# A change to a kernel

A Trainium2 kernel in raw Bass. Each change is traced through the code before it is run; then its result is given, and at the end why.

## The inputs

The reference program's inputs, by name, type and shape:

~~~text
x: float32 [8, 256, 512]
cond_2048: float32 [8, 512]
L0_cond_W_emb: float32 [512, 1024]
L0_cond_b_emb: float32 [1024]
L0_cond_g_norm: float32 [512]
L0_cond_W_qkv: float32 [512, 1536]
L0_cond_g_q: float32 [32]
L0_cond_g_k: float32 [32]
L0_cond_W_out: float32 [512, 512]
L1_cond_Wq: float32 [16, 256, 16]
L1_cond_Wk: float32 [16, 256, 16]
L1_cond_Wv: float32 [16, 256, 16]
L1_cond_Wo: float32 [256, 256]
~~~

## The kernel

This version passes the check below. Parts that the changes do not touch are left out, as marked.

~~~python
import concourse.bass as bass
from concourse import mybir
from contextlib import ExitStack
B, N, D, H, HD = 8, 256, 512, 16, 32
P = 128
NT = N // P
KC = D // P
G = 4
NG = H // G
NP = H // 2
S1, DK = 512, 16
ET, QT = N // P, S1 // P
SHIFT_ROW = 3 * HD
PAIR = 7 * HD
ODD = 3 * HD
# ... lines 16 to 38 left out
def at(batch, per_batch, more):
    return batch * per_batch + more
def wait(eng, sem, value):
    if not isinstance(value, int) or value > 0:
        eng.wait_ge(sem, value)
# ... lines 44 to 48 left out
def build(nc, x, cond, W_emb, b_emb, g_norm, W_qkv, g_q, g_k, W_out, L1_Wq, L1_Wk, L1_Wv, L1_Wo, out):
    ctx = ExitStack()
    with ctx:
# ... lines 52 to 61 left out
        gain_bc = sb("gain_bc", [P, HD])
# ... lines 63 to 69 left out
        wo1 = sb("wo1", [2 * DK, N])[:]
        staging = ExitStack()
        wo1_in = sb("wo1_in", [2 * DK, H, N], F32, staging)
        w1_in = sb("w1_in", [P, 3, ET, DK], F32, staging)
        gq_bc = sb("gq_bc", [P, HD], F32, staging)
        gk_bc = sb("gk_bc", [P, HD], F32, staging)
# ... lines 76 to 81 left out
        qk_split = sb("qk_split", [P, 2, NT, H, 3 * HD], F32R)
        q_stack = sb("q_stack", [SHIFT_ROW + 1, H, N], F32R)
        k_stack = sb("k_stack", [SHIFT_ROW + 1, H, N], F32R)
        qk_raw = sb("qk_raw", [P, NT, 2, D])
        o_hi = sb("o_hi", [P, NG, N], F32R)
        o_lo = sb("o_lo", [P, NG, N], F32R)
        v_raw = sb("v_raw", [P, NT, D])
        e = [sb(f"e{k}", [P, NT, N]) for k in range(2)]
        head_ms = sb("head_ms", [P, 4, H])
        head_y = sb("head_y", [P, 4, H])
        head_t = sb("head_t", [P, H])
        x_in = sb("x_in", [P, NT, D])
        x_ms = sb("x_ms", [P, NT])
        x_y = sb("x_y", [P, NT])
        x_t = sb("x_t", [P, NT])
        xn_T = sb("xn_T", [P, KC, N])
        squares = [xn_T[:, 2 * k:2 * k + 2].rearrange("p c n -> p (c n)") for k in range(2)]
        xn_hi = sb("xn_hi", [P, KC, N], F32R)
        xn_lo = sb("xn_lo", [P, KC, N], F32R)
        v_pad = sb("v_pad", [P, NT, NP, PAIR])
        maxima = sb("maxima", [P, 2, NT, H // 2])
        shift_T = [sb(f"shift_T{k}", [H, P], F32R) for k in range(2)]
        o_n = [sb(f"o_n{k}", [P, N]) for k in range(2)]
        ident_zero = o_n[0][:, 0:P]
        x1 = sb("x1", [P, NT, D])
        mask_bc = sb("mask_bc", [P, S1])
        pad_bias = sb("pad_bias", [P, S1])
        q1 = sb("q1", [96, S1], F32R)[:]
        k1 = sb("k1", [96, S1], F32R)[:]
        head1_T = sb("head1_T", [2 * DK, S1])[:]
        kv1 = sb("kv1", [112, S1])
        sums1 = kv1[0:4 * DK]
        v1 = sb("v1", [P, QT, P], F32R)
        e1 = [sb(f"e1_{k}", [P, S1]) for k in range(2)]
        min1 = sb("min1", [P, QT])
        e1_hi = sb("e1_hi", [P, QT, P], F32R)
        e1_lo = sb("e1_lo", [P, QT, P], F32R)
# ... lines 119 to 126 stand in the diff
        s_wqkv = [sem(f"s_wqkv{k}") for k in range(KC)]
        s_x, s_resid, s_mask, s_out = map(sem, ["s_x", "s_resid", "s_mask", "s_out"])
        s_shift = [sem(f"s_shift{k}") for k in range(2)]
        s_const, s_ident, s_condT, s_condT_sb, s_mod_ps, s_mod_b, s_mod, s_wsplit, s_w1sb, s_wo1sb, s_gain = map(
            sem, ["s_const", "s_ident", "s_condT", "s_condT_sb", "s_mod_ps", "s_mod_b", "s_mod", "s_wsplit",
                  "s_w1sb", "s_wo1sb", "s_gain"])
        s_whi, s_ones, s_wdiag = sem("s_whi"), sem("s_ones"), sem("s_wdiag")
        p_xT, p_qkv, p_stack, p_max, p_maxT, p_logit, p_o, p_wout = map(
            sem, ["p_xT", "p_qkv", "p_stack", "p_max", "p_maxT", "p_logit", "p_o", "p_wout"])
        p_proj1, p_vT, p_score1, p_eT, p_o1, p_out1 = map(
            sem, ["p_proj1", "p_vT", "p_score1", "p_eT", "p_o1", "p_out1"])
        a_xms, a_xln, a_xy, a_xnT, a_raw, a_sq, a_ln, a_y, a_v, a_hi, a_stack, a_e, a_ohi = map(
            sem, ["a_xms", "a_xln", "a_xy", "a_xnT", "a_raw", "a_sq", "a_ln", "a_y", "a_v", "a_hi",
                  "a_stack", "a_e", "a_ohi"])
        a_oln, a_oy = map(sem, ["a_oln", "a_oy"])
        a_q1, a_vT, a_v1, a_e1, a_e1hi, a_sums = map(sem, ["a_q1", "a_vT", "a_v1", "a_e1", "a_e1hi", "a_sums"])
        v_xn, v_x, v_ms, v_nt, v_y, v_qkn, v_stack, v_max, v_shift, v_oy, v_o, v_x1 = map(
            sem, ["v_xn", "v_x", "v_ms", "v_nt", "v_y", "v_qkn", "v_stack", "v_max", "v_shift", "v_oy", "v_o",
                  "v_x1"])
        v_q1, v_k1, v_v1, v_score1, v_e1lo, v_head1, v_x2 = map(
            sem, ["v_q1", "v_k1", "v_v1", "v_score1", "v_e1lo", "v_head1", "v_x2"])
        g_mod, g_xhi, g_xlo, g_kgain, g_split, g_olo = map(
            sem, ["g_mod", "g_xhi", "g_xlo", "g_kgain", "g_split", "g_olo"])
        g_vpad = sem("g_vpad")
# ... lines 151 to 166 left out
        def _(sp):
            sp.dma_start(cond_in[:], cond).then_inc(s_cond, 16)
            sp.dma_start(rows_in[0:8, :], b_emb.rearrange("(c p) -> c p", p=P)).then_inc(s_rows, 16)
            sp.dma_start(rows_in[8:12, :], g_norm.rearrange("(c p) -> c p", p=P)).then_inc(s_rows, 16)
            w_emb_v = W_emb.rearrange("(c p) n -> p c n", p=P)
            def load_x(n):
                if not isinstance(n, int) or n > 0:
                    sp.wait_ge(p_xT, at(n, 2, 0))
                settle(sp, passed_sp, n)
                sp.dma_start(x_in[:], x[n].rearrange("(t p) d -> p t d", p=P)).then_inc(s_x, 16)
            def load_weights():
                for c in range(KC):
                    sp.dma_start(w_emb_in[:, c], w_emb_v[:, c]).then_inc(s_wemb, 16)
                w_qkv_v = W_qkv.rearrange("(c p) n -> p c n", p=P)
                for c in range(KC):
                    sp.dma_start(w_qkv_in[:, c], w_qkv_v[:, c]).then_inc(s_wqkv[c], 16)
                sp.dma_start(gq_bc[:], g_q.partition_broadcast(P)).then_inc(s_gains, 16)
                sp.dma_start(gk_bc[:], g_k.partition_broadcast(P)).then_inc(s_gains, 16)
                sp.dma_start(w_out_in[:], W_out.rearrange("(c p) n -> p c n", p=P)).then_inc(s_wout, 16)
                for k in range(2):
                    sp.dma_start(wo1_in[k * DK:(k + 1) * DK],
                                 L1_Wo.rearrange("(j i) n -> i j n", i=DK)).then_inc(s_wo1, 16)
                for k, w in enumerate((L1_Wq, L1_Wk, L1_Wv)):
                    sp.dma_start(w1_in[:, k], w[1].rearrange("(e p) d -> p e d", p=P)).then_inc(s_w1, 16)
            def shift_rows(half, batch):
                wait(sp, v_shift, at(batch, 2, half + 1))
                settle(sp, passed_sp, batch)
                h0 = half * (H // 2)
                wait(sp, p_logit, at(batch, H, -(H // 2)) if half == 0 else at(batch, H, 0))
                settle(sp, passed_sp, batch)
                for t in range(NT):
                    sp.dma_start(
                        f32(q_stack[SHIFT_ROW:SHIFT_ROW + 1, h0:h0 + H // 2, t * P:(t + 1) * P]),
                        f32(shift_T[half][t * (H // 2):(t + 1) * (H // 2), :]),
                    ).then_inc(s_shift[half], 16)
            def step(r, l, b, f, n):
                if n is not None:
                    load_x(n)
# ... lines 205 to 211 stand in the diff
                    wait(sp, g_pad, at(l, 1, 0))
                    settle(sp, passed_sp, l)
                    sp.dma_start(mask_bc[:], cond[l].partition_broadcast(P)).then_inc(s_mask, 16)
                if r is not None:
                    sp.wait_ge(v_x2, at(r, 2, 2))
                    settle(sp, passed_sp, r)
                    sp.dma_start(out[r].rearrange("(t p) d -> p t d", p=P), x1[:]).then_inc(s_out, 16)
                if l is not None:
                    wait(sp, s_out, at(l, 16, 0))
                    settle(sp, passed_sp, l)
                    sp.dma_start(x1[:], x[l].rearrange("(t p) d -> p t d", p=P)).then_inc(s_resid, 16)
                if b is not None:
                    shift_rows(1, b)
                if f is not None:
                    shift_rows(0, f)
            steps(sp, step)
            sp.wait_ge(s_out, 16 * B)
        @block.gpsimd
        def _(pool):
# ... lines 231 to 239 left out
            for k in (2, 6):
                g.memset(v_pad[:, :, :, k * HD:(k + 1) * HD], 1.0).then_inc(s_const, 1)
            def copy(dst, src):
                return g.tensor_scalar(dst, src, 1.0, 0.0, ALU.mult, ALU.add)
            def gains():
                pool.wait_ge(s_gains, 32)
                g.tensor_tensor(gain_bc[:], gq_bc[:], gk_bc[:], ALU.mult).then_inc(s_gain, 1)
                pool.wait_ge(s_gain, 1)
                g.tensor_scalar(gain_bc[:], gain_bc[:], HD ** -0.5, 0.0, ALU.mult, ALU.add).then_inc(s_gain, 1)
# ... lines 249 to 253 left out
            def layer1_weights():
                pool.wait_ge(s_w1, 48)
                for k in range(3):
                    g.tensor_copy(wq1[:, :, 32 * k:32 * k + DK], w1_in[:, 0]).then_inc(s_w1sb, 1)
                    g.tensor_copy(wk1[:, :, 32 * k:32 * k + DK], w1_in[:, 1]).then_inc(s_w1sb, 1)
                g.tensor_copy(wq1[:, :, 96:96 + DK], w1_in[:, 2]).then_inc(s_w1sb, 1)
            def modulation(n):
                wait(pool, a_xnT, at(n, 4, 0))
# ... lines 262 to 273 left out
            def v_place(f, part):
                pool.wait_ge(a_v, at(f, 2, 2))
                settle(pool, passed_pool, f)
                wait(pool, p_o, at(f, H, -4) if part == 0 else at(f, H, 0))
                settle(pool, passed_pool, f)
                pairs = slice(0, 6) if part == 0 else slice(6, NP)
                for t in range(NT):
                    src = v_raw[:, t].rearrange("p (m k d) -> p m k d", k=2, d=HD)
                    for k in range(2):
                        ins = copy(v_pad[:, t, pairs, 4 * k * HD:(4 * k + 1) * HD], src[:, pairs, k])
                ins.then_inc(g_vpad, 1)
            def k_gain(f, t):
                pool.wait_ge(a_sq, at(f, 4, 2 * t + 2))
                k = qk_raw[:, t, 1].rearrange("p (h d) -> p h d", d=HD)
                gain = gain_bc[:].unsqueeze(1).to_broadcast([P, H, HD])
                g.tensor_tensor(k, k, gain, ALU.mult).then_inc(g_kgain, 1)
            def split(f, j):
                t, k = j // 2, j % 2
                dst = qk_split[:, k, t]
                val = qk_raw[:, t, k].rearrange("p (h d) -> p h d", d=HD)
                lo, again = (1, 2) if k == 0 else (2, 1)
                pool.wait_ge(a_hi, at(f, 4, j + 1))
                g.tensor_tensor(dst[:, :, lo * HD:(lo + 1) * HD], val, f32(dst[:, :, 0:HD]),
                                ALU.subtract).then_inc(g_split, 1)
                copy(dst[:, :, again * HD:(again + 1) * HD], f32(dst[:, :, 0:HD])).then_inc(g_split, 1)
# ... lines 299 to 301 left out
            def mask_bias(l):
                pool.wait_ge(s_mask, at(l, 16, 16))
                settle(pool, passed_pool, l)
                wait(pool, v_score1, at(l, 4, 0))
                settle(pool, passed_pool, l)
                g.tensor_scalar(pad_bias[:], mask_bc[:], -1.0, 1.0, ALU.mult, ALU.add).then_inc(g_pad0, 1)
                pool.wait_ge(g_pad0, at(l, 1, 1))
                settle(pool, passed_pool, l)
                g.tensor_scalar(pad_bias[:], pad_bias[:], NEG, 0.0, ALU.mult, ALU.add).then_inc(g_pad, 1)
# ... lines 311 to 317 left out
            def step(r, l, b, f, n):
# ... lines 319 to 323 left out
                for s in range(H):
# ... lines 325 to 346 left out
        def _(act):
# ... lines 348 to 357 left out
            def x_squares(n, t):
                act.wait_ge(s_x, at(n, 16, 16))
                wait(act, v_x, at(n, 2, 0))
                wait(act, v_ms, at(n, 4, 0))
                a.activation(xn_T[:, 2 * t:2 * t + 2].rearrange("p c n -> p (c n)"), x_in[:, t], ACT.Square,
                             scale=D ** -0.5, accum_out=x_ms[:, t:t + 1]).then_inc(a_xms, 1)
            def x_rsqrt(n):
                act.wait_ge(a_xms, at(n, 2, 2))
                wait(act, v_x, at(n, 2, 0))
                a.activation(x_y[:], x_ms[:], ACT.Ln, bias=eps_col[:]).then_inc(a_xln, 1)
                act.wait_ge(a_xln, at(n, 1, 1))
                a.activation(x_y[:], x_y[:], ACT.Exp, scale=-0.5).then_inc(a_xy, 1)
            def modulate(n, j):
                act.wait_ge(g_mod, at(n, 1, 1))
                act.wait_ge(p_xT, at(n, 2, j + 1))
                for c in (2 * j, 2 * j + 1):
                    a.activation(xn_T[:, c], ps_a[:, (c % 2) * N:(c % 2 + 1) * N], ACT.Identity,
                                 scale=mod_cur[:, c:c + 1], bias=mod_cur[:, KC + c:KC + c + 1]).then_inc(a_xnT, 1)
            def qk_out(f, j):
                t, k = j // 2, j % 2
                act.wait_ge(p_qkv, at(f, 6, j + 1))
                wait(act, g_split, at(f, 8, 0))
                a.activation(qk_raw[:, t, k], ps_a[:], ACT.Copy).then_inc(a_raw, 1)
            def qk_square(f, j):
# ... lines 382 to 387 left out
                a.activation(squares[j % 2], qk_raw[:, t, k], ACT.Square, scale=HD ** -0.5).then_inc(a_sq, 1)
            def qk_rsqrt(f, j):
                act.wait_ge(v_ms, at(f, 4, j + 1))
                wait(act, v_qkn, at(f, 4, 0))
                a.activation(head_y[:, j], head_ms[:, j], ACT.Ln, bias=eps_col[:]).then_inc(a_ln, 1)
                act.wait_ge(a_ln, at(f, 4, j + 1))
                a.activation(head_y[:, j], head_y[:, j], ACT.Exp, scale=-0.5).then_inc(a_y, 1)
            def qk_hi(f, j):
                t, k = j // 2, j % 2
                act.wait_ge(v_qkn, at(f, 4, j + 1))
                wait(act, p_stack, at(f, 4 * NG, 0))
                a.activation(qk_split[:, k, t, :, 0:HD], qk_raw[:, t, k].rearrange("p (h d) -> p h d", d=HD),
                             ACT.Copy).then_inc(a_hi, 1)
            def v_out(f, t):
                act.wait_ge(p_qkv, at(f, 6, 5 + t))
                wait(act, g_vpad, at(f, 2, 0))
                a.activation(v_raw[:, t], ps_a[:], ACT.Copy).then_inc(a_v, 1)
            def stack_out(f, j, ps):
                grp, k, t = j // 4, j // 2 % 2, j % 2
                dst = (q_stack, k_stack)[k]
                act.wait_ge(p_stack, at(f, 4 * NG, j + 1))
                a.activation(dst[0:SHIFT_ROW, grp * G:(grp + 1) * G, t * P:(t + 1) * P],
# ... lines 410 to 416 stand in the diff
                grp, k = pair // 2, pair % 2
# ... lines 418 to 424 stand in the diff
                act.wait_ge(v_o, at(b, NP, 2 * grp + 2))
                wait(act, p_wout, at(b, 2, 0))
                a.activation(o_hi[:, grp], o_n[grp % 2][:], ACT.Copy).then_inc(a_ohi, 1)
            def q1_out(l):
                act.wait_ge(p_proj1, at(l, 2, 1))
                wait(act, p_score1, at(l, 4, 0))
                a.activation(q1, ps_c[0:96, :], ACT.Copy, scale=-(DK ** -0.5)).then_inc(a_q1, 1)
                wait(act, p_vT, at(l, 1, 0))
                a.activation(kv1[96:112], ps_c[96:112, :], ACT.Copy).then_inc(a_vT, 1)
            def v1_hi(l):
                act.wait_ge(p_vT, at(l, 1, 1))
                wait(act, p_o1, at(l, 4, 0))
                a.activation(v1[:, :, 0:DK], ps_c[:, 0:QT * DK].rearrange("p (t d) -> p t d", d=DK),
                             ACT.Copy).then_inc(a_v1, 1)
            def exp1(l, q):
                act.wait_ge(v_score1, at(l, 4, q + 1))
                a.activation(e1[q % 2][:], e1[q % 2][:], ACT.Exp, scale=-1.0,
                             bias=min1[:, q:q + 1]).then_inc(a_e1, 1)
            def e1_hi_out(l, q):
                act.wait_ge(p_eT, at(l, 4, q + 1))
                wait(act, p_o1, at(l, 4, q))
                a.activation(e1_hi[:].rearrange("p t n -> p (t n)"), ps_b[:], ACT.Copy).then_inc(a_e1hi, 1)
            def sums1_out(l, q):
                act.wait_ge(p_o1, at(l, 4, q + 1))
                if q == 0:
                    act.wait_ge(g_k1lo, at(l, 1, 1))
                a.activation(sums1[:, q * P:(q + 1) * P], ps_c[0:4 * DK, 0:P], ACT.Copy).then_inc(a_sums, 1)
            def step(r, l, b, f, n):
                if n is not None and isinstance(n, int) and n == 0:
                    x_squares(n, 0)
                    x_squares(n, 1)
                    x_rsqrt(n)
                    weights_hi()
                if f is not None and isinstance(f, int) and f == 0:
                    wout_hi_part()
                for s in range(H):
                    if b is not None:
# ... lines 462 to 467 stand in the diff
                        sums1_out(l, PV1_SLOTS[s])
                    if f is not None and QKV_SLOTS.get(s, 9) < 4:
                        qk_out(f, QKV_SLOTS[s])
                    if f is not None and 4 <= QKV_SLOTS.get(s, 9) < 6:
                        v_out(f, QKV_SLOTS[s] - 4)
                    if b is not None and s in STACK3_SLOTS:
                        stack_out(b, STACK3_SLOTS[s][0], ps_b)
                    if f is not None and s in STACK_SLOTS:
                        stack_out(f, STACK_SLOTS[s][0], ps_a)
                    if l is not None:
                        if s == 8:
                            q1_out(l)
                        if s == 9:
                            v1_hi(l)
                        if s in E1T_SLOTS:
                            e1_hi_out(l, E1T_SLOTS[s])
                        if s - 1 in SCORE1_SLOTS:
                            exp1(l, SCORE1_SLOTS[s - 1])
                    if f is not None and s in NORM_SLOTS:
                        qk_rsqrt(f, NORM_SLOTS[s])
                    if f is not None and QKV_SLOTS.get(s, 9) < 4:
                        qk_square(f, QKV_SLOTS[s])
                    if l is not None and s == 1:
                        o_hi_part(l, NG - 1)
                    if f is not None and s in HI_SLOTS:
                        qk_hi(f, HI_SLOTS[s])
                    if b is not None and s in O_SPLIT_SLOTS:
                        o_hi_part(b, O_SPLIT_SLOTS[s])
                    if n is not None and not (isinstance(n, int) and n == 0):
                        if s in (6, 7):
                            x_squares(n, s - 6)
                        if s == 8:
# ... lines 500 to 507 stand in the diff
            v = nc.vector
            dve.wait_ge(s_condT, 1)
            v.tensor_copy(cond_T[:].rearrange("p b c -> p c b"),
                          ps_a[:, 0:KC * B].rearrange("p (c b) -> p c b", b=B)).then_inc(s_condT_sb, 1)
            v.tensor_copy(biasgain_T[:], ps_a[:, 64:76]).then_inc(s_condT_sb, 1)
            def all_modulations():
                dve.wait_ge(s_condT_sb, 2)
                dve.wait_ge(s_mod_ps, 1)
                v.tensor_tensor(mod_all[:].rearrange("p b c -> p c b"),
                                ps_b[:, 0:2 * KC * B].rearrange("p (c b) -> p c b", b=B),
                                biasgain_T[:, 0:8].unsqueeze(2).to_broadcast([P, 8, B]), ALU.add).then_inc(s_mod_b, 1)
                dve.wait_ge(s_mod_b, 1)
                v.tensor_scalar(mod_all[:, :, 0:KC], mod_all[:, :, 0:KC], 1.0, None, ALU.add).then_inc(s_mod, 1)
                dve.wait_ge(s_mod, 1)
                v.tensor_tensor(mod_all[:, :, 0:KC], mod_all[:, :, 0:KC],
                                biasgain_T[:, 8:12].unsqueeze(1).to_broadcast([P, B, KC]), ALU.mult).then_inc(s_mod, 1)
# ... lines 524 to 528 left out
            def more_weights():
# ... lines 530 to 535 left out
                v.memset(f32(k_stack[SHIFT_ROW:SHIFT_ROW + 1, :, :]), 1.0).then_inc(s_ones, 1)
                v.memset(f32(v1[:, :, 2 * DK:]), 1.0).then_inc(s_ones, 1)
            def newton(y, ms, t, count, seen):
                v.tensor_tensor(t, y, y, ALU.mult).then_inc(count, 1)
                dve.wait_ge(count, seen(1))
                v.scalar_tensor_tensor(out=t, in0=ms, scalar=EPS, in1=t, op0=ALU.add, op1=ALU.mult).then_inc(count, 1)
                dve.wait_ge(count, seen(2))
                v.tensor_scalar(t, t, -0.5, 1.5, ALU.mult, ALU.add).then_inc(count, 1)
                dve.wait_ge(count, seen(3))
                return v.tensor_tensor(y, y, t, ALU.mult)
            def x_normalise(n):
# ... lines 547 to 549 left out
                for t in range(NT):
                    v.tensor_scalar(x_in[:, t], x_in[:, t], x_y[:, t:t + 1], None, ALU.mult).then_inc(v_x, 1)
            def mean_squares(f, j):
                dve.wait_ge(a_sq, at(f, 4, j + 1))
                v.tensor_reduce(head_ms[:, j], squares[j % 2].rearrange("p (h d) -> p h d", d=HD),
                                AX.X, ALU.add).then_inc(v_ms, 1)
            def qk_norm(f, j):
                t, k = j // 2, j % 2
                dve.wait_ge(a_y, at(f, 4, j + 1))
                newton(head_y[:, j], head_ms[:, j], head_t[:], v_nt, lambda m: at(f, 12, 3 * j + m)).then_inc(v_y, 1)
                dve.wait_ge(v_y, at(f, 4, j + 1))
                dve.wait_ge(a_raw, at(f, 4, j + 1))
                if k == 1:
                    dve.wait_ge(g_kgain, at(f, 2, t + 1))
                val = qk_raw[:, t, k].rearrange("p (h d) -> p h d", d=HD)
                v.tensor_tensor(val, val, head_y[:, j].unsqueeze(2).to_broadcast([P, H, HD]),
                                ALU.mult).then_inc(v_qkn, 1)
            def stack_out(f, j, ps):
                grp, k, t = j // 4, j // 2 % 2, j % 2
                dst = (q_stack, k_stack)[k]
                dve.wait_ge(p_stack, at(f, 4 * NG, j + 1))
                v.tensor_copy(dst[0:SHIFT_ROW, grp * G:(grp + 1) * G, t * P:(t + 1) * P],
# ... lines 572 to 578 stand in the diff
                wait(dve, s_shift[half], at(batch, 32, 0))
                v.tensor_scalar(shift_T[half][:], (ps_a, ps_c)[half][0:H, 0:P], -1.0, None, ALU.mult).then_inc(v_shift, 1)
# ... lines 581 to 589 stand in the diff
                dve.wait_ge(v_oy, at(b, 2 * NP, 2 * pair + 2))
                v.scalar_tensor_tensor(out=o, in0=dens, scalar=2.0, in1=o, op0=ALU.add,
                                       op1=ALU.mult).then_inc(v_o, 1)
            def x1_out(l, t):
                dve.wait_ge(p_wout, at(l, 2, t + 1))
                dve.wait_ge(s_resid, at(l, 16, 16))
                v.tensor_tensor(x1[:, t], ps_c[:], x1[:, t], ALU.add).then_inc(v_x1, 1)
            def q1_lo(l):
                dve.wait_ge(a_q1, at(l, 1, 1))
                dve.wait_ge(a_vT, at(l, 1, 1))
                v.scalar_tensor_tensor(out=q1[32:64], in0=ps_c[32:64, :], scalar=-(DK ** -0.5),
                                       in1=f32(q1[32:64]), op0=ALU.mult, op1=ALU.subtract).then_inc(v_q1, 1)
# ... lines 602 to 608 stand in the diff
                v.tensor_tensor(v1[:, :, DK:2 * DK], ps_c[:, 0:QT * DK].rearrange("p (t d) -> p t d", d=DK),
                                f32(v1[:, :, 0:DK]), ALU.subtract).then_inc(v_v1, 1)
            def score1(l, q):
                dve.wait_ge(p_score1, at(l, 4, q + 1))
                dve.wait_ge(g_pad, at(l, 1, 1))
                wait(dve, p_eT, at(l, 4, q - 1) if q >= 2 else at(l, 4, 0))
                settle(dve, passed_dve, l)
                v.tensor_tensor_reduce(out=e1[q % 2][:], in0=ps_c[:], in1=pad_bias[:], scale=1.0, scalar=3e38,
                                       op0=ALU.add, op1=ALU.min, accum_out=min1[:, q:q + 1]).then_inc(v_score1, 1)
            def e1_lo_out(l, q):
# ... lines 619 to 632 stand in the diff
            def step(r, l, b, f, n):
                if n is not None and isinstance(n, int) and n == 0:
                    x_normalise(n)
                    all_modulations()
                    weights_lo()
                if f is not None and isinstance(f, int) and f == 0:
                    more_weights()
                for s in range(H):
                    if b is not None and s in MAX3_SLOTS:
# ... lines 642 to 653 stand in the diff
                        x2_out(r, 0)
                        x2_out(r, 1)
                    if l is not None:
                        if s == 8:
                            q1_lo(l)
                        if s == 9:
                            v1_lo(l)
                            k1_mask(l)
                        if s in E1T_SLOTS:
                            e1_lo_out(l, E1T_SLOTS[s])
                    for h in (MAX3_SLOTS.get(s, ())[1:] if b is not None else ()):
                        row_max(b, h)
                    for h in (MAX_SLOTS.get(s, ())[1:] if f is not None else ()):
# ... lines 667 to 682 stand in the diff
                        shift_out(f, 0)
            steps(dve, step)
        @block.tensor
        def _(pe):
            mm, tr = nc.tensor.matmul, nc.tensor.transpose
            pe.wait_ge(s_ident, 1)
            pe.wait_ge(s_cond, 16)
            pe.wait_ge(s_rows, 32)
            for c in range(KC):
                tr(ps_a[:, c * B:(c + 1) * B], cond_in[:, c * P:(c + 1) * P], ident[0:B, 0:B])
            tr(ps_a[:, 64:76], rows_in[0:12, :], ident[0:12, 0:12]).then_inc(s_condT, 1)
            def modulation_product():
                pe.wait_ge(s_condT_sb, 2)
                pe.wait_ge(s_wemb, 16 * KC)
                for m in range(2 * KC):
                    for c in range(KC):
                        ins = mm(ps_b[:, m * B:(m + 1) * B], w_emb_in[:, c, m * P:(m + 1) * P], cond_T[:, :, c],
                                 start=(c == 0), stop=(c == KC - 1))
                ins.then_inc(s_mod_ps, 1)
            def product3(ps, a_hi_, a_lo_, w_hi_, w_lo_, toks, cols, part):
                todo = [(a, w, c) for c in range(KC) for a, w in ((a_hi_, w_hi_), (a_lo_, w_hi_), (a_hi_, w_lo_))]
                half = len(todo) // 2
                for n in range(part * half, (part + 1) * half):
                    a, w, c = todo[n]
                    ins = mm(ps[:], a[:, c, toks], w[:, c, cols], start=(n == 0), stop=(n == len(todo) - 1))
                return ins
            freed = {"a": (s_condT_sb, 2), "b": (s_mod_b, 1), "c": None}
            def use(name, reader, value):
                if freed[name] is not None:
                    wait(pe, *freed[name])
                freed[name] = (reader, value)
                return {"a": ps_a, "b": ps_b, "c": ps_c}[name]
            def x_T(n, j):
                ps = use("a", a_xnT, at(n, 4, 2 * j + 2))
                pe.wait_ge(v_x, at(n, 2, 2))
                for c in range(2):
                    for t in range(NT):
                        ins = tr(ps[:, c * N + t * P:c * N + (t + 1) * P],
                                 x_in[:, t, (2 * j + c) * P:(2 * j + c + 1) * P], ident)
                ins.then_inc(p_xT, 1)
            def qkv_product(f, j, part):
# ... lines 724 to 728 left out
                ins = product3(ps_a, xn_hi, xn_lo, wqkv_hi, wqkv_lo, slice(t * P, (t + 1) * P),
                               slice(k * D, (k + 1) * D), part)
                if part == 1:
                    ins.then_inc(p_qkv, 1)
            def out_product(l, t, part):
                if part == 0:
                    use("c", v_x1, at(l, 2, t + 1))
                    pe.wait_ge(g_olo, at(l, NG, NG))
                ins = product3(ps_c, o_hi, o_lo, wout_hi, wout_lo, slice(t * P, (t + 1) * P), slice(0, D), part)
                if part == 1:
                    ins.then_inc(p_wout, 1)
            def stack(f, j):
                grp, k, t = j // 4, j // 2 % 2, j % 2
                name = ("ab", "ab", "aa", "bc")[grp][j % 2]
                ps = use(name, (a_stack, v_stack)[j % 2], at(f, 8, j // 2 + 1))
                pe.wait_ge(g_split, at(f, 8, 2 * (2 * t + k) + 2))
                for h in range(G):
                    ins = tr(ps[0:SHIFT_ROW, h * P:(h + 1) * P].bitcast(F32R), qk_split[:, k, t, grp * G + h, :],
# ... lines 747 to 757 stand in the diff
                ps = use("ac"[half], v_shift, at(batch, 2, half + 1))
                pe.wait_ge(v_max, at(batch, H, (half + 1) * (H // 2)))
                tr(ps[0:H, 0:P], maxima[:, half].rearrange("p t h -> p (t h)"), ident).then_inc(p_maxT, 1)
            def logits(b, h):
                wait(pe, a_e, at(b, H, h - 1))
                pe.wait_ge(s_shift[h // 8], at(b, 32, 32))
                for t in range(NT):
                    ins = mm(ps_logit[h % 2][:, t * N:(t + 1) * N], k_stack[:, h, t * P:(t + 1) * P],
                             q_stack[:, h, :], start=True, stop=True)
                ins.then_inc(p_logit, 1)
# ... lines 768 to 779 stand in the diff
                w, m = ((wq1, 112), (wk1, 96))[k]
                ps = use("c", (v_q1, v_k1)[k], at(l, 1, 1))
                pe.wait_ge(v_x1, at(l, 2, 2))
                for t in range(ET):
                    ins = mm(ps[0:m, :], w[:, t, :], x1[:, t, :], start=(t == 0), stop=(t == ET - 1))
                ins.then_inc(p_proj1, 1)
            def v1_T(l):
                ps = use("c", v_v1, at(l, 1, 1))
                pe.wait_ge(a_vT, at(l, 1, 1))
                settle(pe, passed_pe, l)
                for t in range(QT):
                    ins = tr(ps[:, t * DK:(t + 1) * DK], kv1[96:112, t * P:(t + 1) * P], ident[96:112, 96:112])
                ins.then_inc(p_vT, 1)
            def scores1(l, q):
                ps = use("c", v_score1, at(l, 4, q + 1))
                pe.wait_ge(v_q1, at(l, 1, 1))
                pe.wait_ge(g_k1lo, at(l, 1, 1))
                mm(ps[:], q1[:, q * P:(q + 1) * P], k1, start=True, stop=True).then_inc(p_score1, 1)
            def e1_transposes(l, q):
                ps = use("b", v_e1lo, at(l, 4, q + 1))
                pe.wait_ge(a_e1, at(l, 4, q + 1))
                for t in range(QT):
                    ins = tr(ps[:, t * P:(t + 1) * P], e1[q % 2][:, t * P:(t + 1) * P], ident)
                ins.then_inc(p_eT, 1)
            def weighted_v1(l, q):
                ps = use("c", a_sums, at(l, 4, q + 1))
                pe.wait_ge(v_e1lo, at(l, 4, q + 1))
                pe.wait_ge(v_v1, at(l, 1, 1))
                for t in range(QT):
                    mm(ps[:, 0:P], v1[:, t, :], e1_hi[:, t, :], start=(t == 0), stop=False)
                    ins = mm(ps[:, 0:P], v1[:, t, :], e1_lo[:, t, :], start=False, stop=(t == QT - 1))
# ... lines 811 to 817 stand in the diff
                    modulation_product()
                if b is not None:
                    freed["a"] = (v_shift, at(b, 2, 1))
                if r is not None:
                    freed["b"] = (v_e1lo, at(r, 4, 4))
                    freed["c"] = (a_sums, at(r, 4, 3))
                if f is not None and isinstance(f, int) and f == 0:
                    pe.wait_ge(s_wsplit, KC)
                if b is not None and isinstance(b, int) and b == 0:
                    pe.wait_ge(s_ones, 2)
                if l is not None and isinstance(l, int) and l == 0:
                    pe.wait_ge(s_wsplit, KC + 1)
                    pe.wait_ge(s_w1sb, 7)
                    pe.wait_ge(s_wo1sb, 1)
                for s in range(H):
                    def products(part):
                        if f is not None and s in QKV_SLOTS:
                            qkv_product(f, QKV_SLOTS[s], part)
                        if l is not None and s in WOUT_SLOTS:
                            out_product(l, WOUT_SLOTS[s], part)
                    def stacks(k):
                        if b is not None and s in STACK3_SLOTS:
                            stack(b, STACK3_SLOTS[s][k])
                        if f is not None and s in STACK_SLOTS:
                            stack(f, STACK_SLOTS[s][k])
                    def maxima_products(k):
                        for h in (MAX3_SLOTS.get(s, ())[k:k + 1] if b is not None else ()):
                            max_logits(b, h)
                        for h in (MAX_SLOTS.get(s, ())[k:k + 1] if f is not None else ()):
                            max_logits(f, h)
                    if r is not None and s == 0:
                        weighted_v1(r, 3)
                    if l is not None and s in PV1_SLOTS:
                        weighted_v1(l, PV1_SLOTS[s])
# ... lines 852 to 857 stand in the diff
                    if l is not None and s == 9:
# ... lines 859 to 868 stand in the diff
                    maxima_products(1)
                    if l is not None:
                        if s in PROJ1_SLOTS:
                            project1(l, PROJ1_SLOTS[s])
                        if s in SCORE1_SLOTS:
                            scores1(l, SCORE1_SLOTS[s])
                    stacks(1)
                    if s in MAX_T_SLOTS:
                        half = MAX_T_SLOTS[s]
                        batch = f if half == 0 else b
                        if batch is not None:
                            max_T(batch, half)
                    if n is not None and s in XT_SLOTS:
                        x_T(n, XT_SLOTS[s])
            steps(pe, step)
_INS = ['x', 'cond_2048', 'L0_cond_W_emb', 'L0_cond_b_emb', 'L0_cond_g_norm', 'L0_cond_W_qkv', 'L0_cond_g_q',
        'L0_cond_g_k', 'L0_cond_W_out', 'L1_cond_Wq', 'L1_cond_Wk', 'L1_cond_Wv', 'L1_cond_Wo']
_OUT = ((B, N, D), 'float32')
# ... lines 887 to 902 left out
~~~

## The check

Each version is built for the chip and then run in the instruction-level simulator with its race detector on. The run must end, and the outputs must be finite and agree with the reference within bounds. A version can fail by a data race, a semaphore race, a deadlock, NaN or inf, wrong values, a read of memory that it has not written, or a refusal by the build. The simulator fills memory that was never written with NaN and refuses most reads of bytes that still belong to an earlier tile. The race detector takes semaphore waits and drains, with what follows from them, as order. Queue order serves between TensorE's matmuls and transposes, except in the row-tile case below; on another engine it does not order a compute instruction's write after an earlier compute instruction's read, whatever the distance. It also counts as data races, when nothing orders them, two engines on one PSUM bank and 32-partition quadrant, reads included; two matmuls from different row tiles of one tiling mode into one bank and quadrant; and two Pool instructions in which different Q7 cores both read or both write the same 16 partitions, the cores being counted from each operand's start partition. A wait on an engine's compute instruction covers its earlier compute instructions. Most reads of SBUF or PSUM bytes last written under another tensor's name are refused, padding included.

## Change 1, to the kernel above

~~~diff
--- before.py
+++ after.py
@@ -119,8 +119,8 @@
         def bank(name):
             return ctx.enter_context(nc.psum_tensor(name, [P, 512], F32))
         ps_logit = [bank(f"ps_logit{k}") for k in range(2)]
-        ps_max = bank("ps_max")
-        ps_o = [bank(f"ps_o{k}") for k in range(2)]
+        ps_max = [bank(f"ps_max{k}") for k in range(2)]
+        ps_o = bank("ps_o")
         ps_a, ps_b, ps_c = bank("ps_a"), bank("ps_b"), bank("ps_c")
         s_cond, s_rows, s_wemb, s_wout, s_wo1, s_w1, s_gains = map(
             sem, ["s_cond", "s_rows", "s_wemb", "s_wout", "s_wo1", "s_w1", "s_gains"])
@@ -205,7 +205,7 @@
                     if isinstance(n, int) and n == 0:
                         load_weights()
                 if l is not None:
-                    wait(sp, v_head1, at(l, 3, 0))
+                    wait(sp, v_head1, at(l, 12, 0))
                     settle(sp, passed_sp, l)
                     wait(sp, v_k1, at(l, 1, 0))
                     settle(sp, passed_sp, l)
@@ -410,7 +410,7 @@
                              ps[0:SHIFT_ROW, :].rearrange("p (h n) -> p h n", h=G), ACT.Copy).then_inc(a_stack, 1)
             def exp(b, h):
                 act.wait_ge(p_logit, at(b, H, h + 1))
-                wait(act, p_o, at(b, H, h - 1) if h >= 2 else at(b, H, 0))
+                wait(act, p_o, at(b, H, h - 1))
                 a.activation(e[h % 2][:].rearrange("p t n -> p (t n)"), ps_logit[h % 2][:],
                              ACT.Exp).then_inc(a_e, 1)
             def o_reciprocal(b, pair):
@@ -418,7 +418,7 @@
                 act.wait_ge(p_o, at(b, H, 2 * pair + 2))
                 wait(act, g_olo, at(b, NG, grp - 1) if grp >= 2 else at(b, NG, 0))
                 o = o_n[grp % 2][k * 2 * HD:(k + 1) * 2 * HD, :]
-                a.activation(o, ps_o[pair % 2][2 * HD:4 * HD, 0:N], ACT.Ln).then_inc(a_oln, 1)
+                a.activation(o, ps_o[2 * HD:4 * HD, 0:N], ACT.Ln).then_inc(a_oln, 1)
                 act.wait_ge(a_oln, at(b, NP, pair + 1))
                 a.activation(o, o, ACT.Exp, scale=-1.0).then_inc(a_oy, 1)
             def o_hi_part(b, grp):
@@ -462,6 +462,8 @@
                         exp(b, s)
                     if s == 0 and l is not None:
                         o_reciprocal(l, NP - 1)
+                    if b is not None and s % 2 == 0 and s >= 2:
+                        o_reciprocal(b, s // 2 - 1)
                     if r is not None and s == 0:
                         sums1_out(r, 3)
                     if l is not None and s in PV1_SLOTS:
@@ -500,8 +502,6 @@
                             x_rsqrt(n)
                     if n is not None and s in XT_SLOTS:
                         modulate(n, XT_SLOTS[s])
-                    if b is not None and s % 2 == 0 and s >= 2:
-                        o_reciprocal(b, s // 2 - 1)
             steps(act, step)
         @block.vector
         def _(dve):
@@ -572,7 +572,7 @@
                               ps[0:SHIFT_ROW, :].rearrange("p (h n) -> p h n", h=G)).then_inc(v_stack, 1)
             def row_max(b, h):
                 dve.wait_ge(p_max, at(b, H, h + 1))
-                v.tensor_reduce(maxima[:, h // 8, :, h % 8], ps_max[:].rearrange("p (t n) -> p t n", t=NT),
+                v.tensor_reduce(maxima[:, h // 8, :, h % 8], ps_max[h % 2][:].rearrange("p (t n) -> p t n", t=NT),
                                 AX.X, ALU.max).then_inc(v_max, 1)
             def shift_out(batch, half):
                 dve.wait_ge(p_maxT, at(batch, 2, half + 1))
@@ -581,9 +581,8 @@
             def o_norm(b, pair):
                 grp, k = pair // 2, pair % 2
                 dve.wait_ge(a_oy, at(b, NP, pair + 1))
-                ps = ps_o[pair % 2]
                 o = o_n[grp % 2][k * 2 * HD:(k + 1) * 2 * HD, :]
-                sums, dens = ps[0:2 * HD, 0:N], ps[2 * HD:4 * HD, 0:N]
+                sums, dens = ps_o[0:2 * HD, 0:N], ps_o[2 * HD:4 * HD, 0:N]
                 v.scalar_tensor_tensor(out=dens, in0=dens, scalar=-1.0, in1=o, op0=ALU.mult,
                                        op1=ALU.mult).then_inc(v_oy, 1)
                 v.tensor_tensor(o, sums, o, ALU.mult).then_inc(v_oy, 1)
@@ -602,7 +601,7 @@
             def k1_mask(l):
                 dve.wait_ge(p_proj1, at(l, 2, 2))
                 dve.wait_ge(s_mask, at(l, 16, 16))
-                wait(dve, v_head1, at(l, 3, 0))
+                wait(dve, v_head1, at(l, 12, 0))
                 v.tensor_tensor(kv1[0:96], ps_c[0:96, :], mask_bc[0:96, :], ALU.mult).then_inc(v_k1, 1)
             def v1_lo(l):
                 dve.wait_ge(a_v1, at(l, 1, 1))
@@ -619,14 +618,16 @@
                 dve.wait_ge(a_e1hi, at(l, 4, q + 1))
                 v.tensor_tensor(e1_lo[:].rearrange("p t n -> p (t n)"), ps_b[:],
                                 f32(e1_hi[:]).rearrange("p t n -> p (t n)"), ALU.subtract).then_inc(v_e1lo, 1)
-            def head1_out(r):
-                dve.wait_ge(a_sums, at(r, 4, 4))
-                wait(dve, p_out1, at(r, 2, 0))
-                v.reciprocal(head1_T, sums1[2 * DK:4 * DK]).then_inc(v_head1, 1)
-                dve.wait_ge(v_head1, at(r, 3, 1))
-                v.tensor_tensor(head1_T, head1_T, sums1[0:2 * DK], ALU.mult).then_inc(v_head1, 1)
-                dve.wait_ge(v_head1, at(r, 3, 2))
-                v.tensor_tensor(head1_T, head1_T, mask_bc[0:2 * DK], ALU.mult).then_inc(v_head1, 1)
+            def head1_out(l, q):
+                cols = slice(q * P, (q + 1) * P)
+                dve.wait_ge(a_sums, at(l, 4, q + 1))
+                wait(dve, p_out1, at(l, 2, 0))
+                v.reciprocal(head1_T[:, cols], sums1[2 * DK:4 * DK, cols]).then_inc(v_head1, 1)
+                dve.wait_ge(v_head1, at(l, 12, 3 * q + 1))
+                v.tensor_tensor(head1_T[:, cols], head1_T[:, cols], sums1[0:2 * DK, cols], ALU.mult).then_inc(v_head1, 1)
+                dve.wait_ge(v_head1, at(l, 12, 3 * q + 2))
+                v.tensor_tensor(head1_T[:, cols], head1_T[:, cols], mask_bc[0:2 * DK, cols],
+                                ALU.mult).then_inc(v_head1, 1)
             def x2_out(r, t):
                 dve.wait_ge(p_out1, at(r, 2, t + 1))
                 v.tensor_tensor(x1[:, t], (ps_b, ps_c)[t][:], x1[:, t], ALU.add).then_inc(v_x2, 1)
@@ -642,12 +643,16 @@
                         row_max(b, MAX3_SLOTS[s][0])
                     if f is not None and s in MAX_SLOTS:
                         row_max(f, MAX_SLOTS[s][0])
+                    if l is not None and s == 0:
+                        o_norm(l, NP - 1)
+                    if b is not None and s % 2 == 0 and s >= 2:
+                        o_norm(b, s // 2 - 1)
                     if f is not None and s in NORM_SLOTS:
                         qk_norm(f, NORM_SLOTS[s])
                     if f is not None and QKV_SLOTS.get(s, 9) < 4:
                         mean_squares(f, QKV_SLOTS[s])
-                    if r is not None and s == 1:
-                        head1_out(r)
+                    if r is not None and s in (0, 1):
+                        head1_out(r, s + 2)
                     if l is not None and s in WOUT_SLOTS:
                         x1_out(l, WOUT_SLOTS[s])
                     if r is not None and s == 3:
@@ -667,16 +672,14 @@
                         row_max(f, h)
                     if l is not None and s in SCORE1_SLOTS:
                         score1(l, SCORE1_SLOTS[s])
+                    if l is not None and s in (14, 15):
+                        head1_out(l, s - 14)
                     if b is not None and s in STACK3_SLOTS:
                         stack_out(b, STACK3_SLOTS[s][1], ps_c)
                     if f is not None and s in STACK_SLOTS:
                         stack_out(f, STACK_SLOTS[s][1], ps_b if s < 12 else ps_a)
                     if s == 4 and b is not None:
                         shift_out(b, 1)
-                    if l is not None and s == 0:
-                        o_norm(l, NP - 1)
-                    if b is not None and s % 2 == 0 and s >= 2:
-                        o_norm(b, s // 2 - 1)
                     if n is not None and s == 9 and not (isinstance(n, int) and n == 0):
                         x_normalise(n)
                     if s == 14 and f is not None:
@@ -747,11 +750,11 @@
                              ident_r[:])
                 ins.then_inc(p_stack, 1)
             def max_logits(b, h):
-                wait(pe, v_max, at(b, H, h))
+                wait(pe, v_max, at(b, H, h - 1))
                 pe.wait_ge(a_stack, at(b, 8, 2 * (h // G + 1)))
                 pe.wait_ge(v_stack, at(b, 8, 2 * (h // G + 1)))
                 for t in range(NT):
-                    ins = mm(ps_max[:, t * N:(t + 1) * N], q_stack[0:SHIFT_ROW, h, t * P:(t + 1) * P],
+                    ins = mm(ps_max[h % 2][:, t * N:(t + 1) * N], q_stack[0:SHIFT_ROW, h, t * P:(t + 1) * P],
                              k_stack[0:SHIFT_ROW, h, :], start=True, stop=True)
                 ins.then_inc(p_max, 1)
             def max_T(batch, half):
@@ -768,12 +771,12 @@
             def weighted_v(b, h):
                 pair, odd = h // 2, h % 2
                 if odd == 0:
-                    wait(pe, v_o, at(b, NP, pair - 1))
+                    wait(pe, v_o, at(b, NP, pair))
                 pe.wait_ge(a_e, at(b, H, h + 1))
                 pe.wait_ge(g_vpad, at(b, 2, 1 if pair < 6 else 2))
                 for t in range(NT):
                     lhsT = v_pad[:, t, pair, odd * ODD:odd * ODD + P]
-                    ins = mm(ps_o[pair % 2][:, 0:N], lhsT, e[h % 2][:, t, :],
+                    ins = mm(ps_o[:, 0:N], lhsT, e[h % 2][:, t, :],
                              start=(odd == 0 and t == 0), stop=(odd == 1 and t == NT - 1))
                 ins.then_inc(p_o, 1)
             def project1(l, k):
@@ -811,7 +814,7 @@
                 ins.then_inc(p_o1, 1)
             def out1(r, t):
                 ps = use("bc"[t], v_x2, at(r, 2, t + 1))
-                pe.wait_ge(v_head1, at(r, 3, 3))
+                pe.wait_ge(v_head1, at(r, 12, 12))
                 mm(ps[:], wo1[:, t * P:(t + 1) * P], head1_T, start=True, stop=True).then_inc(p_out1, 1)
             def step(r, l, b, f, n):
                 if n is not None and isinstance(n, int) and n == 0:
@@ -852,6 +855,10 @@
                     products(0)
                     if b is not None:
                         logits(b, s)
+                    if b is not None and s >= 1:
+                        weighted_v(b, s - 1)
+                    if l is not None and s == 0:
+                        weighted_v(l, H - 1)
                     maxima_products(0)
                     products(1)
                     stacks(0)
@@ -859,10 +866,6 @@
                         v1_T(l)
                     if l is not None and s in E1T_SLOTS:
                         e1_transposes(l, E1T_SLOTS[s])
-                    if b is not None and s >= 1:
-                        weighted_v(b, s - 1)
-                    if l is not None and s == 0:
-                        weighted_v(l, H - 1)
                     if r is not None and s == 3:
                         out1(r, 0)
                         out1(r, 1)
~~~

### Trace

1. Hunks in order.
   - Banks: `ps_max` becomes a list of two, `ps_o` becomes one.
   - SP mask load: `v_head1` wait goes from 3 to 12 per batch.
   - ACT `exp`: the `p_o` wait becomes `at(b, H, h - 1)` for every h. `o_reciprocal` reads the single `ps_o`, and its call moves to just after `exp`.
   - DVE: `row_max` reads `ps_max[h % 2]`. `o_norm` uses the single `ps_o`. `k1_mask` waits on 12 per batch.
   - DVE `head1_out(l, q)` works per 128 columns: q 0 and 1 at slots 14 and 15 of step l, q 2 and 3 at slots 0 and 1 with r. `o_norm` moves up, after the first row maxima.
   - PE: `max_logits` waits `h - 1` and writes bank `h % 2`. `weighted_v` waits `v_o` at `pair`, writes `ps_o`, and is issued right after `logits`. `out1` waits on 12.

2. Space. Before: 2 logit + 1 max + 2 o + 3 = 8 banks. After: 2 + 2 + 1 + 3 = 8. The Trainium skill gives 8 banks of 2 KiB per partition, and each tensor is [128, 512] fp32, exactly one bank. It fits, and no SBUF tensor changes.

3. Can PE overwrite `ps_max[h % 2]` before its reader is done? `max_logits` with h = 2 waits `v_max` >= 1, which is row_max 0, the last reader of bank 0. With h = 15 it waits for 14, so row_max 13 is done. With h = 0 of batch b it waits 16b - 1, so head 14 of the previous batch is done, and that head used bank 0. With h = 1 it waits 16b, so head 15 is done. Batch 0 gives -1 and 0, which `wait` skips. DVE reads one bank while PE fills the other, so there is no bank conflict. `row_max` still waits `h + 1`, and `max_T` still waits for 8 or 16 maxima.

4. Does the single `ps_o` hold one pair at a time? `weighted_v(b, 2)` is pair 1 and waits `v_o` >= 8b + 1, the last operation of `o_norm(b, 0)`. That operation comes after `v_oy` has been awaited, which covers the read of `sums` and the rewrite of `dens`; it reads `dens` itself. ACT's Ln of `ps_o` is covered because `o_norm` waits `a_oy`, later than the Ln. Pair 0 of a new batch waits 8b, so pair 7 of the previous batch is done. Pair 7 waits 8b + 7. The odd head adds to the same bank with `start` false, and no other start falls in that bank between. PE and its two readers are therefore kept apart.

5. Is `e` safe under the looser `exp` wait? `exp(b, 0)` writes `e[0]` and waits `p_o` >= 16b - 1, so head 14 has been multiplied and `e[0]` is free. `exp(b, 1)` waits 16b, so head 15 has released `e[1]`. `exp(b, 15)` waits 16b + 14, so head 13 is done. The wait is exact.

6. Can the new order stop? Slot 2: PE issues `logits(b, 2)`, then `weighted_v(b, 1)`, which needs `a_e` 2 from ACT slot 1. ACT slot 2 runs `exp(b, 2)`, needing `p_o` 1 from PE slot 1, then `o_reciprocal(b, 0)`, needing `p_o` 2 from the product just issued. DVE slot 2 takes its first row maxima from PE slot 2, then `o_norm(b, 0)`. PE slot 3 issues `weighted_v(b, 2)` and needs `v_o` 1 from DVE slot 2. Every edge points to an earlier slot, or to an earlier place in the same slot.
   Slot 0: `weighted_v(l, 15)` follows `logits(b, 0)`. ACT `exp(b, 0)` no longer needs it, and `o_reciprocal(l, 7)` then does. DVE `o_norm(l, 7)` follows, and PE slot 1 waits for it.
   Slot 14: pair 6 is normalised on ACT and DVE, and PE slot 15 issues `weighted_v(b, 14)` needing `v_o` 7. This also closes.

7. Does moving `o_reciprocal` forward on ACT meet a wait on Pool too early? Pair 0 at slot 2 waits `g_olo` >= 4b, the last low part of the previous batch, whose `o_hi_part(l, 3)` stands in ACT slot 1. Pair 4 at slot 10 waits for group 0's low part. `o_hi_part(b, 0)` needs pair 1, made in slot 4. The Pool step order and `O_SPLIT_SLOTS` are left out. If Pool placed that low part behind work that needs late ACT slot 2 there would be a cycle, but no printed line shows one. The wait itself is the same, so `o_n` stays protected.

8. Are the counts of `v_head1` right? Each q adds 3. q = 0 waits 1 and 2; q = 3 waits 10 and 11, before its second and third operations. Four pieces total 12, which `out1` awaits. SP and `k1_mask` wait 12l, all of the previous batch, before replacing `mask_bc` or `kv1[0:96]`. No reader of the old mask or sums remains.

9. Can the pieces touch bytes too early? Columns `q*128:(q+1)*128` of `sums1` are written by `sums1_out(l, q)`, and `a_sums` q + 1 is awaited. ACT meanwhile writes other columns. `head1_T` was read by `out1` of the previous batch. `wait(dve, p_out1, at(l, 2, 0))` covers both products, which PE issues at slot 3, well before slot 14. DVE has already waited for `s_mask` in `k1_mask` at slot 9. Operand partitions are as before: 0:32 with 0:32 for the products. All 512 columns are written before `out1`.

10. Is `a_sums` available at slots 14 and 15? `PV1_SLOTS` is left out, but `freed["c"] = (a_sums, at(r, 4, 3))` means q 0 to 2 are all multiplied within step l, with q 3 in the next. One q per slot key, in rising order and ending by 15, puts q 0 at 13 or earlier and q 1 at 14 or earlier. DVE therefore waits on earlier ACT slots. Slot 0 needs q 2 from the previous step; slot 1 needs q 3 from ACT slot 0. SP's wait for 12l is met at DVE slot 1, before `k1_mask` at 9. No cycle appears.

11. Remaining moves. On DVE, `o_norm` now precedes `qk_norm` and `x1_out`; it writes only `o_n` and `ps_o`, which neither touches. On PE, moving `weighted_v` ahead of the maxima changes no `use` record, since `ps_o` is outside `freed`. `v_place` still counts `p_o`.

12. Weighing. The riskiest new access is `weighted_v` starting a pair in the only `ps_o` bank; `wait(pe, v_o, at(b, NP, pair))` closes it. What is left is a hang through Pool's unprinted order, which the printed lines do not support. The forecast is a pass.

Verdict before the run: it passes the check (chance of passing: 84 in 100).

### Result

The version passed the check.

## Why change 1 passed

A near version failed with a data race:

~~~text
PsumBankConflict: PSUM bank conflict (core 0): PE WRITE(ps_o) and the earlier Activation READ(ps_o) both use PSUM bank 4, partitions 64-95, and nothing orders them: the earlier instruction is Activation instruction #66 and engine PE is only synchronized with Activation instructions through #61.
Prior Instruction I-748 : ACT Activation wait:S[p_o]>=2 out=[dt.float32@o_n0_set:[[256, 64], [1, 256]]] in=[dt.float32@ps_o_set+32768:[[512, 64], [1, 256]], 0, 1, 0] func=ActivationFunctionType.Ln  update:S[a_oln]++1
[cut]
~~~

From that version to this one (the hunks that bear on the fault; 8 others are left out):

~~~diff
--- before.py
+++ after.py
@@ -121,6 +121,5 @@
         ps_logit = [bank(f"ps_logit{k}") for k in range(2)]
         ps_max = [bank(f"ps_max{k}") for k in range(2)]
-        ps_o_both = bank("ps_o")
-        ps_o = [ps_o_both[:, k * N:(k + 1) * N] for k in range(2)]
+        ps_o = bank("ps_o")
         ps_a, ps_b, ps_c = bank("ps_a"), bank("ps_b"), bank("ps_c")
         s_cond, s_rows, s_wemb, s_wout, s_wo1, s_w1, s_gains = map(
@@ -774,10 +772,10 @@
                 pair, odd = h // 2, h % 2
                 if odd == 0:
-                    wait(pe, v_o, at(b, NP, pair - 1))
+                    wait(pe, v_o, at(b, NP, pair))
                 pe.wait_ge(a_e, at(b, H, h + 1))
                 pe.wait_ge(g_vpad, at(b, 2, 1 if pair < 6 else 2))
                 for t in range(NT):
                     lhsT = v_pad[:, t, pair, odd * ODD:odd * ODD + P]
-                    ins = mm(ps_o[pair % 2], lhsT, e[h % 2][:, t, :],
+                    ins = mm(ps_o[:, 0:N], lhsT, e[h % 2][:, t, :],
                              start=(odd == 0 and t == 0), stop=(odd == 1 and t == NT - 1))
                 ins.then_inc(p_o, 1)
~~~

The place most likely to break is the single bank `ps_o`, which every head pair now shares. Before PE starts pair p, ACT must have read the previous pair's denominators and DVE must have normalised them. The line that ensures this is `wait(pe, v_o, at(b, NP, pair))`. For pair 1 of batch 0 it asks for `v_o` >= 1. That increment ends `o_norm(0, 0)`, which waited for `a_oy`, which in turn follows the Ln behind `a_oln`.

The near version put both pairs in one bank, in halves of `ps_o_both`, and kept `at(b, NP, pair - 1)`, so pair 1 waited for 0 and the wait was skipped. Its `a_e` wait does not help, since `exp(0, 2)` precedes pair 0's Ln on ACT. The message shows that Ln, waiting `S[p_o]>=2` and writing `o_n0_set`, as #66, with PE synchronised only through #61. The PE write is likely `weighted_v(0, 2)`.

The rule is in the check's text and the message: two engines on one bank and 32-partition quadrant must be ordered. The Trainium skill's PSUM page agrees that disjoint columns of a bank still collide. The passing kernel before the change kept the pairs in two banks, so `pair - 1` was enough there.

On a chip. No chip run of this version is shown, and a pass in the simulator leaves that open.

The trace in hindsight. The forecast was right. Step 4 decided it: the wait of 8b + 1 for pair 1 puts both readers of pair 0 before the next write, and the near version's bank conflict is what an older value would allow. Step 7 rested on Pool's unprinted order and step 10 on the left-out `PV1_SLOTS`; the run settles the doubt about a hang in both for the simulator.

To carry over. When pairs that had separate PSUM banks are put into one bank, even in disjoint columns, check that the writer's wait covers the other pair's last reader on every engine, and recount that wait's value for pair 1 of the first batch.
